# Regrouping of the attention queries: group sizes, the split around the expert phase, the full-precision group and the schedule of max pairs

A Trainium2 kernel in raw Bass, reviewed for correctness before it was run.

## The reference

~~~python
import numpy as np
import jax
import jax.numpy as jnp
def _softmax(x, axis=-1):
    return jax.nn.softmax(x, axis=axis)
def _gelu(x):
    return jax.nn.gelu(x, approximate=True)
def _silu(x):
    return jax.nn.silu(x)
def _sigmoid(x):
    return jax.nn.sigmoid(x)
def _layernorm(x, axis=-1, eps=1e-05):
    m = jnp.mean(x, axis=axis, keepdims=True)
    v = jnp.var(x, axis=axis, keepdims=True)
    return (x - m) / jnp.sqrt(v + eps)
def _scatter_add(tgt, idx, src, axis=0):
    return tgt.at[idx].add(src)
def _segment_sum(src, seg, n):
    return jax.ops.segment_sum(src, seg, n)
kernel_name = 'mk_prb_d1_jaxref_r8_4bef2e'
def setup_inputs(seed: int=0):
    np.random.seed(seed)
    _w = jnp.asarray
    def _L0_attn_setup():
        import jax, jax.numpy as jnp
        import numpy as np
        N_HEAD = 16
        HEAD_SIZE = 128
        EMBED = 128
        MULTI_HEAD_SIZE = HEAD_SIZE // N_HEAD
        B, S = (4, 256)
        key = jax.random.key(seed)
        k1, k2, k3, k4 = jax.random.split(key, 4)
        x = jax.random.normal(k1, (B, S, EMBED), dtype=jnp.float32)
        w_qkv = jax.random.normal(k2, (3 * HEAD_SIZE, EMBED), dtype=jnp.float32) * 0.02
        w_proj = jax.random.normal(k3, (EMBED, HEAD_SIZE), dtype=jnp.float32) * 0.02
        b_proj = jax.random.normal(k4, (EMBED,), dtype=jnp.float32) * 0.02
        return {'x': x, 'w_qkv': w_qkv, 'w_proj': w_proj, 'b_proj': b_proj}
    _L0_attn_in = _L0_attn_setup()
    def _L0_ffn_setup():
        import jax, jax.numpy as jnp
        import numpy as np
        D_IN, D_H, D_OUT = (128, 128, 128)
        D_MOE = 512
        N_EXPERTS = 8
        TOP_K = 2
        key = jax.random.key(seed)
        ks = jax.random.split(key, 10)
        s = lambda d: 1.0 / np.sqrt(d)
        x = jax.random.normal(ks[0], (2, 256, D_IN), dtype=jnp.float32)
        W_in = jax.random.normal(ks[1], (D_IN, D_H), dtype=jnp.float32) * s(D_IN)
        b_in = jnp.zeros((D_H,), jnp.float32)
        W_gate = jax.random.normal(ks[2], (D_H, N_EXPERTS), dtype=jnp.float32) * s(D_H)
        b_gate = jnp.zeros((N_EXPERTS,), jnp.float32)
        W1 = jax.random.normal(ks[3], (N_EXPERTS, D_H, D_MOE), dtype=jnp.float32) * s(D_H)
        b1 = jnp.zeros((N_EXPERTS, D_MOE), jnp.float32)
        W2 = jax.random.normal(ks[4], (N_EXPERTS, D_MOE, D_H), dtype=jnp.float32) * s(D_MOE)
        b2 = jnp.zeros((N_EXPERTS, D_H), jnp.float32)
        W_out = jax.random.normal(ks[5], (D_H, D_OUT), dtype=jnp.float32) * s(D_H)
        b_out = jnp.zeros((D_OUT,), jnp.float32)
        return {'x': x, 'W_in': W_in, 'b_in': b_in, 'W_gate': W_gate, 'b_gate': b_gate, 'W1': W1, 'b1': b1, 'W2': W2, 'b2': b2, 'W_out': W_out, 'b_out': b_out}
    _L0_ffn_in = _L0_ffn_setup()
    _d = {'L0_attn_x': _L0_attn_in['x'], 'L0_attn_w_qkv': _L0_attn_in['w_qkv'], 'L0_attn_w_proj': _L0_attn_in['w_proj'], 'L0_attn_b_proj': _L0_attn_in['b_proj'], 'L0_ffn_W_in': _L0_ffn_in['W_in'], 'L0_ffn_b_in': _L0_ffn_in['b_in'], 'L0_ffn_W_gate': _L0_ffn_in['W_gate'], 'L0_ffn_b_gate': _L0_ffn_in['b_gate'], 'L0_ffn_W1': _L0_ffn_in['W1'], 'L0_ffn_b1': _L0_ffn_in['b1'], 'L0_ffn_W2': _L0_ffn_in['W2'], 'L0_ffn_b2': _L0_ffn_in['b2'], 'L0_ffn_W_out': _L0_ffn_in['W_out'], 'L0_ffn_b_out': _L0_ffn_in['b_out']}
    _x0 = _d['L0_attn_x']
    _d['L0_attn_x'] = jax.random.normal(jax.random.fold_in(jax.random.key(seed), 1), (1, 2048, 128), dtype=_x0.dtype)
    del _x0
    return _d
def reference(L0_attn_x, L0_attn_w_qkv, L0_attn_w_proj, L0_attn_b_proj, L0_ffn_W_in, L0_ffn_b_in, L0_ffn_W_gate, L0_ffn_b_gate, L0_ffn_W1, L0_ffn_b1, L0_ffn_W2, L0_ffn_b2, L0_ffn_W_out, L0_ffn_b_out):
    def _L0_attn_ref(x, w_qkv, w_proj, b_proj):
        import jax, jax.numpy as jnp
        import numpy as np
        N_HEAD = 16
        HEAD_SIZE = 128
        EMBED = 128
        MULTI_HEAD_SIZE = HEAD_SIZE // N_HEAD
        B, S = (4, 256)
        qkv = jnp.einsum('bse,he->bsh', x, w_qkv)
        q, k, v = jnp.split(qkv, 3, axis=-1)
        scale = 1.0 / np.sqrt(MULTI_HEAD_SIZE).astype(np.float32)
        scores = jnp.einsum('bqh,bkh->bqk', q, k) * scale
        probs = jax.nn.softmax(scores, axis=-1)
        out = jnp.einsum('bqk,bkh->bqh', probs, v)
        Bn, Sn, H = out.shape
        out = jnp.swapaxes(out, 1, 2).reshape(Bn, Sn, H)
        out = jnp.einsum('bsh,eh->bse', out, w_proj) + b_proj
        return out
    def _L0_ffn_ref(x, W_in, b_in, W_gate, b_gate, W1, b1, W2, b2, W_out, b_out):
        import jax, jax.numpy as jnp
        import numpy as np
        D_IN, D_H, D_OUT = (128, 128, 128)
        D_MOE = 512
        N_EXPERTS = 8
        TOP_K = 2
        B, S, _ = x.shape
        h = x @ W_in + b_in
        t = h.reshape(B * S, -1)
        logits = t @ W_gate + b_gate
        probs = jax.nn.softmax(logits, axis=-1)
        topv, topi = jax.lax.top_k(probs, TOP_K)
        topv = topv / jnp.sum(topv, axis=-1, keepdims=True)
        route = jnp.zeros_like(probs).at[jnp.arange(t.shape[0])[:, None], topi].set(topv)
        mid = jax.nn.relu(jnp.einsum('nd,edh->neh', t, W1) + b1)
        eout = jnp.einsum('neh,ehd->ned', mid, W2) + b2
        moe_out = jnp.einsum('ne,ned->nd', route, eout)
        out = moe_out.reshape(B, S, -1) @ W_out + b_out
        return out
    x = L0_attn_x
    xn = _layernorm(x, axis=-1)
    x = x + _L0_attn_ref(xn, L0_attn_w_qkv, L0_attn_w_proj, L0_attn_b_proj) + _L0_ffn_ref(xn, L0_ffn_W_in, L0_ffn_b_in, L0_ffn_W_gate, L0_ffn_b_gate, L0_ffn_W1, L0_ffn_b1, L0_ffn_W2, L0_ffn_b2, L0_ffn_W_out, L0_ffn_b_out)
    return x
_drawn_inputs = setup_inputs
def setup_inputs(seed=0):
    import zlib
    import numpy as np
    out = dict(_drawn_inputs(seed))
    spreads = {'L0_ffn_b_in': (0.0, 0.1),
     'L0_ffn_b_gate': (0.0, 0.1),
     'L0_ffn_b1': (0.0, 0.492),
     'L0_ffn_b2': (0.0, 0.356),
     'L0_ffn_b_out': (0.0, 0.1)}
    factors = {'L0_attn_w_qkv': 8.0, 'L0_attn_w_proj': 8.0, 'L0_attn_b_proj': 8.994}
    for name, (base, spread) in spreads.items():
        noise = np.random.default_rng([zlib.crc32(name.encode()), seed]).standard_normal(out[name].shape)
        drawn = base * np.exp(spread * noise) if base else spread * noise
        out[name] = jnp.asarray(drawn.astype(out[name].dtype))
    for name, factor in factors.items():
        out[name] = (out[name] * factor).astype(out[name].dtype)
    return out
~~~

## The kernel before

This version passed the check below.

Parts that the change does not touch are left out, as marked.

~~~python
import concourse.bass as bass
from concourse import mybir
from contextlib import ExitStack
FP32 = mybir.dt.float32
FP32R = mybir.dt.float32r
I32 = mybir.dt.int32
ALU = mybir.AluOpType
ACT = mybir.ActivationFunctionType
AX = mybir.AxisListType
def attention_moe_kernel(nc, x, w_qkv, w_proj, b_proj, w_in, b_in, w_gate, b_gate,
                         w1, b1, w2, b2, w_out, b_out, out):
    P = 128
    S, D = x.shape[1], x.shape[2]
    NT = S // P
    NE, _, DM = w1.shape
    HC = DM // P
    BK = 512
    NR = S // BK
    TB = BK // P
    TOPK = 2
    SL = P
    MT = (TOPK * S + NE * (SL - 1)) // SL
    MS = MT + 1
    ER = 2 * DM + D + HC
    HW = D + NE
    HEADS = 16
    SCALE = 1.0 / float(D // HEADS) ** 0.5
    EPS = 1e-5
    LOWEST = -3.0e38
    GROUPS = [(0, 256), (256, 256), (512, 512), (1024, 512), (1536, 256), (1792, 256)]
    PRE = 3
    WHOLE = 0
    PAIR_STEP = [[4, 5, 5, 6], [1, 2, 2, 3, 3, 4, 4, 5], [1, 2, 4, 5, 7, 8, 10, 11], [1, 4, 7, 10], [1, 2, 3, 4], []]
    NG = len(GROUPS)
    SIZE = [n for _, n in GROUPS]
    CH = [BK // n for n in SIZE]
    STEPS = [NT // c for c in CH]
    FIRST = [sum(STEPS[:g]) for g in range(NG + 1)]
    TILES = [n // P for n in SIZE]
    PAIRS = [2 * t for t in TILES]
    FIRST_PAIR = [sum(PAIRS[:g]) for g in range(NG + 1)]
    ROUNDS = [t // 2 for t in TILES]
    FIRST_ROUND = [sum(ROUNDS[:g]) for g in range(NG + 1)]
    BASE_B = FIRST[PRE]
    LAST = FIRST[NG]
    PLAIN = FIRST[WHOLE]
    BY_DVE = [2, 2, 3, 3]
    NORMED = [sum(BY_DVE[:r + 1]) for r in range(NR)]
    def group_of(i):
        return max(g for g in range(NG) if FIRST[g] <= i)
    def pairs_at(g, k):
        return [m for m, at in enumerate(PAIR_STEP[g]) if at == k]
    def weighed_at(s):
        return [j for j in range(NT) if 5 + (13 * (j + 1)) // 8 == s]
    BLOCK_AT = {12: 0, 21: 1, 25: 2}
    ctx = ExitStack()
    with ctx:
        def sb(name, shape, dt=FP32):
            return ctx.enter_context(nc.sbuf_tensor(name, shape, dt))
        def sem(name):
            return ctx.enter_context(nc.semaphore(name))
        def raw(ap):
            return ap.bitcast(FP32)
        slots_in = nc.dram_tensor("slots_in", (MT * SL, D), FP32, kind="Internal").ap()
        slots_out = nc.dram_tensor("slots_out", (MT * SL, D), FP32, kind="Internal").ap()
        x_sb = sb("x_sb", [P, NT, D])
        xn = sb("xn", [P, NT, D])
        xn_hi = sb("xn_hi", [P, NT, D], FP32R)
        xn_lo = sb("xn_lo", [P, NT, D], FP32R)
        xnT_hi = sb("xnT_hi", [P, S], FP32R)
        xnT_lo = sb("xnT_lo", [P, S], FP32R)
        hl = sb("hl", [P, NT, HW])
        q_hi = sb("q_hi", [P, 2, BK], FP32R)
        q_lo = sb("q_lo", [P, 2, BK], FP32R)
        pf = sb("pf", [P, 3, BK])
        ph = sb("ph", [P, 3, BK], FP32R)
        pl = sb("pl", [P, 3, BK], FP32R)
        ut = sb("ut", [P, BK])
        o_sb = sb("o_sb", [P, 2, 2, D])
        wtab = sb("wtab", [P, NE, ER])
        wst = sb("wst", [P, 4, ER])
        mid = sb("mid", [P, 2, HC, SL])
        xg = sb("xg", [P, 8, D])
        xgT = sb("xgT", [P, 2, SL])
        y_sb = sb("y_sb", [P, 4, D])
        cT = sb("cT", [P, BK])
        ident = sb("ident", [P, HW])
        less0 = sb("less0", [P, P])
        tri = sb("tri", [P, P])
        ones = sb("ones", [P, P])
        w_raw = sb("w_raw", [P, 4, D])
        wdiff = sb("wdiff", [P, 3, D])
        w_in_raw = sb("w_in_raw", [P, D])
        b1_raw = sb("b1_raw", [NE * HC, P])
        winT = sb("winT", [P, D])
        mm_hi = sb("mm_hi", [P, D], FP32R)
        mm_lo = sb("mm_lo", [P, D], FP32R)
        hw_hi = sb("hw_hi", [P, HW], FP32R)
        hw_lo = sb("hw_lo", [P, HW], FP32R)
        wvT = sb("wvT", [P, D + 2])
        wpT = sb("wpT", [P, D])
        wo_sb = sb("wo_sb", [P, D])
        bsum = sb("bsum", [P, 2, D])
        bg_sb = sb("bg_sb", [P, NE])
        stats = sb("stats", [P, NT, 6])
        mv = sb("mv", [P, NT, 2])
        veps = sb("veps", [P, NT])
        std = sb("std", [P, NT])
        rstd = sb("rstd", [P, NT])
        newton = sb("newton", [P, NT])
        nmr = sb("nmr", [P, NT])
        part_max = sb("part_max", [P, 2, TB, 2])
        neg_max = sb("neg_max", [P, 2, TB])
        rinv = sb("rinv", [P, 2, 2])
        lg = sb("lg", [P, NT, NE])
        eq = sb("eq", [P, NT, NE])
        choice = sb("choice", [P, TOPK, NT, NE])
        slot_f = sb("slot_f", [P, TOPK, NT])
        both = sb("both", [P, NT, NE])
        desc = sb("desc", [P, NE])
        first_tile = sb("first_tile", [P, NE, NT])
        tot = sb("tot", [P, NE, NT])
        cum = sb("cum", [P, NE, NT])
        thr = sb("thr", [P, NT])
        over = sb("over", [P, NE, NT])
        tiles_e = sb("tiles_e", [P, NE])
        tiles_c = sb("tiles_c", [P, NE])
        tiles_x = sb("tiles_x", [P, NE])
        tile_no = sb("tile_no", [P, MS])
        cmp = sb("cmp", [P, MS, NE])
        texp_f = sb("texp_f", [P, MS])
        texp = sb("texp", [P, MS], I32)
        top1 = sb("top1", [P, NT])
        top2 = sb("top2", [P, NT])
        pick = sb("pick", [P, NT])
        gap = sb("gap", [P, NT])
        e2 = sb("e2", [P, NT])
        den = sb("den", [P, NT])
        gate1 = sb("gate1", [P, NT])
        gate2 = sb("gate2", [P, NT])
        slots = sb("slots", [P, TOPK, NT], I32)
        zero = wst[:, :, :].rearrange("p a n -> p (a n)")[:, 0:16 * D]
        z = wtab[:, 0:4, :].rearrange("p e n -> p (e n)")[:, 0:NT * TOPK * D].rearrange("p (j c d) -> p j c d", c=TOPK, d=D)
        ps = ctx.enter_context(nc.psum_tensor("ps", [P, 8, BK], FP32))
        MX, UB, MA, MB = 3, 5, 6, 7
        Z = {n: sem(n) for n in """
            qkv_loaded w_loaded b1_loaded wlate_loaded tab_loaded consts ones_ready zero_ready zeroed ln_link ln_std_in std_ready ln_bias_ready
            xn_ready xn_act_ready wdiff_ready wT_done wT_copied mm_lo_ready hw_done hw_hi_ready hw_lo_ready
            xT_done xT_hi xT_lo xnn_hi_ready xnn_lo_ready x_biased
            hl_done hl_ready route_link gap_ready e2_ready both_ready prefix_done prefix_read slots_ready experts_ready gates_ready
            scattered
            q_done q_hi_ready q_lo_ready max_done max_read neg_max_ready row_done row_ready
            st_done ph_done pf_done lo_done pv_done ut_copied out_done rinv_link o_ready proj_done x_added
            staged xgT_done xgT_ready l1_done mid_act_ready mid_dve_ready y_done y_ready
            z_weighed c_ready cT_done cT_copied wo_done moe_added stored
            """.split()}
        s_x = [sem(f"x_loaded{r}") for r in range(NR)]
        s_xg = [sem(f"xg_loaded{r}") for r in range(8)]
        s_y = [sem(f"y_stored{r}") for r in range(4)]
        s_z = [sem(f"z_loaded{j}") for j in range(NT)]
        def st_bank(i):
            return i % 3 if i < BASE_B else (i - BASE_B + 2) % 3
        def keys(i):
            g = group_of(i)
            k = i - FIRST[g]
            return [CH[g] * k + h for h in range(CH[g])]
        def cols(g, h):
            return slice(SIZE[g] * h, SIZE[g] * (h + 1))
        def pair_bank(g, m):
            return 2 + 2 * (m % 2) if g == 0 else MX
        def hl_banks(r):
            b = 4 if r == 0 else 0
            return ps[:, b:b + 2, 0:2 * HW].rearrange("p b (j n) -> p b j n", n=HW)
        def y_bank(t):
            return UB if t % 2 == 0 else MB
        block = ctx.enter_context(nc.Block())
        @block.sync
        def _(sp):
            xv = x.rearrange("o (p j) e -> p (o j) e", p=P)
            for r in range(NR):
                sp.dma_start(x_sb[:, TB * r:TB * (r + 1), :], xv[:, TB * r:TB * (r + 1), :]).then_inc(s_x[r], 16)
            def rows(v, n):
                return v.rearrange("(a n) -> a n", a=1).to_broadcast([P, n])
            sp.dma_start(b1_raw[:, :], b1.rearrange("e (c p) -> (e c) p", p=P)).then_inc(Z["b1_loaded"], 16)
            sp.dma_start(bg_sb[:, :], rows(b_gate, NE)).then_inc(Z["b1_loaded"], 16)
            sp.dma_start(bsum[:, 0, :], rows(b_proj, D)).then_inc(Z["wlate_loaded"], 16)
            sp.dma_start(bsum[:, 1, :], rows(b_out, D)).then_inc(Z["wlate_loaded"], 16)
            sp.dma_start(wo_sb[:, :], w_out).then_inc(Z["wlate_loaded"], 16)
            RZ = MT * SL // P
            zv = slots_in.rearrange("(p r) d -> p (r d)", p=P)
            sp.wait_ge(Z["zero_ready"], 1)
            sp.wait_ge(Z["w_loaded"], 16 * 4)
            sp.wait_ge(Z["b1_loaded"], 16 * 2)
            for a in range(0, RZ, 16):
                b = min(a + 16, RZ)
                sp.dma_start(zv[:, a * D:b * D], zero[:, 0:(b - a) * D]).then_inc(Z["zeroed"], 16)
            for e in range(NE):
                sp.dma_start(wtab[:, e, 0:DM], w1[e]).then_inc(Z["tab_loaded"], 16)
                sp.dma_start(wtab[:, e, DM:2 * DM].rearrange("p (c d) -> p c d", d=D),
                             w2[e].rearrange("(c p) d -> p c d", p=P)).then_inc(Z["tab_loaded"], 16)
            sp.dma_start(wtab[:, :, 2 * DM:2 * DM + D], b2.rearrange("(a e) d -> a e d", a=1).to_broadcast([P, NE, D])
                         ).then_inc(Z["tab_loaded"], 16)
            xg_src = slots_in.rearrange("(t p) d -> t p d", p=P)
            y_dst = slots_out.rearrange("(t p) d -> t p d", p=P)
            def load_xg(t):
                if t >= 8:
                    sp.wait_ge(Z["xgT_done"], t - 7)
                sp.dma_start(xg[:, t % 8, :], xg_src[t]).then_inc(s_xg[t % 8], 16)
            def store_y(t):
                sp.wait_ge(Z["y_ready"], t + 1)
                sp.dma_start(y_dst[t], y_sb[:, t % 4, :]).then_inc(s_y[t % 4], 16)
            sp.wait_ge(Z["scattered"], 16 * TOPK * NT)
            for t in range(8):
                load_xg(t)
            for t in range(MT):
                if 3 <= t < MT - 5:
                    load_xg(t + 5)
                store_y(t)
            ov = out.rearrange("o (p j) e -> p (o j) e", p=P)
            cuts = [TB * r for r in range(NR)] + [GROUPS[NG - 1][0] // P, NT]
            for a, b in zip(cuts, cuts[1:]):
                sp.wait_ge(Z["moe_added"], (b - 1) // TB + 1)
                sp.wait_ge(Z["x_added"], sum(q < P * b for q, _ in GROUPS))
                sp.dma_start(ov[:, a:b, :], x_sb[:, a:b, :]).then_inc(Z["stored"], 16)
            sp.wait_ge(Z["stored"], 16 * (NR + 1))
        @block.gpsimd
        def _(pool):
            pool.memset(ident[:, 0:P], 0.0).then_inc(Z["consts"], 1)
            pool.memset(xn[:, :, 0:1], 1.0).then_inc(Z["consts"], 1)
            pool.memset(wvT[:, D:D + 2], 0.0).then_inc(Z["consts"], 1)
            pool.wait_ge(Z["consts"], 3)
            pool.affine_select(out=ident[:, 0:P], in_=ident[:, 0:P], compare_op=ALU.not_equal, fill=1.0,
                               base=0, pattern=[[-1, P]], channel_multiplier=1).then_inc(Z["consts"], 1)
# ... lines 234 to 307 left out
        def _(act):
# ... lines 309 to 373 left out
            def beside(g, k):
                if k == 0 and g + 1 < NG:
                    q_high(g + 1)
                if k == 1 and g not in (0, PRE):
                    copy_u(g - 1)
            def before(g, k):
                if k == STEPS[g] - 1 and g + 1 < NG:
                    row(g + 1)
            for g in range(PRE):
                for k in range(STEPS[g]):
                    before(g, k)
# ... lines 385 to 402 left out
            xgT_copy(0)
            copy_u(PRE - 1)
            xgT_copy(1)
            mid_relu(0)
# ... lines 407 to 421 left out
            act.wait_ge(Z["gates_ready"], 1)
            for g in range(PRE, NG):
                for k in range(STEPS[g]):
                    s = FIRST[g] + k - BASE_B
# ... lines 426 to 436 left out
        def _(dve):
# ... lines 438 to 513 left out
            def add_out(g):
                first = GROUPS[g][0] // P
                at = x_sb[:, first:first + TILES[g], :]
                dve.wait_ge(Z["proj_done"], FIRST_ROUND[g + 1])
# ... lines 518 to 580 left out
            def tail(g, k):
                if k in (2, 4) and (k - 2) // 2 < ROUNDS[g - 1]:
                    scale_out(g - 1, (k - 2) // 2)
                if k == 1 + 2 * ROUNDS[g - 1]:
                    add_out(g - 1).then_inc(Z["x_added"], 1)
            for g in range(PRE):
                for k in range(STEPS[g]):
                    if FIRST[g] + k >= PLAIN:
                        low(FIRST[g] + k)
                    for m in pairs_at(g, k):
                        pair_max(g + 1, m)
                    if k == PAIR_STEP[g][-1]:
                        row_max(g + 1)
                    if k == 0:
# ... lines 595 to 618 left out
            for t in range(MT):
                if t + 1 < MT:
                    mid_relu(t + 1)
                if t == 0:
                    for r in range(ROUNDS[PRE - 1]):
                        scale_out(PRE - 1, r)
                if t == 1:
                    add_out(PRE - 1).then_inc(Z["x_added"], 1)
                y_add(t)
            def combine(j):
# ... lines 629 to 631 left out
            def moe_add(b):
                at = x_sb[:, TB * b:TB * (b + 1), :]
                dve.wait_ge(Z["wo_done"], b + 1)
                dve.wait_ge(Z["x_added"], min(NG - 1, sum(q < BK * (b + 1) for q, _ in GROUPS)))
                dve.tensor_tensor(at, ps[:, MX + 1, :].rearrange("p (j e) -> p j e", e=D), at, ALU.add).then_inc(Z["moe_added"], 1)
            for g in range(PRE, NG):
                for k in range(STEPS[g]):
                    i = FIRST[g] + k
                    s = i - BASE_B
                    low(i)
                    for m in pairs_at(g, k):
                        pair_max(g + 1, m)
                    if g + 1 < NG and k == PAIR_STEP[g][-1]:
                        row_max(g + 1)
                    if k == 0 and g + 1 < NG:
                        q_low(g + 1)
                    if g > PRE:
                        tail(g, k)
                    for j in weighed_at(s):
# ... lines 651 to 659 left out
        def _(pe):
# ... lines 661 to 698 left out
            def q_project(g):
                n = SIZE[g]
                p0 = GROUPS[g][0] // NT
                xq = [t[:, :].rearrange("e (j p) -> e j p", p=P)[:, :, p0:p0 + n // NT] for t in (xnT_hi, xnT_lo)]
                at = ps[:, MA, 0:n].rearrange("e (j p) -> e j p", j=NT)
# ... lines 704 to 759 left out
            def values(i):
                g = group_of(i)
                first, final = i == FIRST[g], i == FIRST[g + 1] - 1
                dst = ps[:, UB, 0:SIZE[g]]
                if first and g == PRE:
                    pe.wait_ge(Z["y_ready"], MT)
                elif first and g > 0:
                    pe.wait_ge(Z["ut_copied"], g)
                if g < WHOLE:
                    pe.wait_ge(Z["pf_done"], i + 1)
                    for h, c in enumerate(keys(i)):
# ... lines 771 to 774 left out
                pe.wait_ge(Z["ph_done"], i - PLAIN + 1)
                if g == WHOLE:
                    pe.wait_ge(Z["xnn_lo_ready"], keys(i)[-1] // TB + 1)
                for h, c in enumerate(keys(i)):
# ... lines 779 to 785 left out
            def out_rows(g, r):
                n = FIRST_ROUND[g] + r
                pe.wait_ge(Z["ut_copied"], g + 1)
                if n >= 1:
                    pe.wait_ge(Z["o_ready"], n)
                if g == PRE - 1:
                    pe.wait_ge(Z["row_ready"], PRE + 1)
                else:
                    pe.wait_ge(Z["q_lo_ready"], min(NG, g + 3))
# ... lines 795 to 798 left out
            def project(g, r):
                n = FIRST_ROUND[g] + r
                pe.wait_ge(Z["o_ready"], n + 1)
                if r == 0:
                    pe.wait_ge(Z["x_added"], g)
                    if g == 0:
                        pe.wait_ge(Z["prefix_read"], 1)
                    if g == PRE:
                        pe.wait_ge(Z["y_ready"], MT)
                for k in range(2):
# ... lines 809 to 817 left out
            def beside(g, k):
                if k == 0 and g + 1 < NG:
                    n = FIRST_ROUND[g] if g == PRE else FIRST_ROUND[max(g - 1, 0)]
                    if n > 0:
                        pe.wait_ge(Z["o_ready"], n)
                    q_project(g + 1)
                for m in pairs_at(g, k):
                    if m == 0:
                        pe.wait_ge(Z["q_hi_ready"], g + 2)
                    if g > PRE:
                        pe.wait_ge(Z["moe_added"], 1)
                    pair(g + 1, m)
# ... lines 830 to 834 left out
            def after(g, k):
                for r in range(ROUNDS[g - 1]):
                    if k == 2 + 2 * r:
                        out_rows(g - 1, r)
                    if k == 3 + 2 * r:
                        project(g - 1, r)
            for g in range(PRE):
                for k in range(STEPS[g]):
                    i = FIRST[g] + k
# ... lines 844 to 852 left out
            def xg_transpose(t):
                pe.wait_ge(s_xg[t % 8], 16 * (t // 8 + 1))
                if t == 0:
                    pe.wait_ge(Z["max_read"], FIRST_PAIR[PRE + 1])
                else:
                    pe.wait_ge(Z["xgT_ready"], t)
# ... lines 859 to 872 left out
            def layer2(t):
                pe.wait_ge(Z["mid_act_ready"], t + 1)
                pe.wait_ge(Z["mid_dve_ready"], t + 1)
                if t == 0:
                    pe.wait_ge(Z["ut_copied"], PRE)
                elif t == 1:
                    pe.wait_ge(Z["x_added"], PRE)
                else:
                    pe.wait_ge(Z["y_ready"], t - 1)
# ... lines 882 to 890 left out
            for t in range(MT):
# ... lines 892 to 899 left out
                if t == 0:
                    for r in range(ROUNDS[PRE - 1]):
                        out_rows(PRE - 1, r)
                if t == 1:
                    for r in range(ROUNDS[PRE - 1]):
                        project(PRE - 1, r)
                layer2(t)
            def moe_transpose(b):
                pe.wait_ge(Z["c_ready"], TB * (b + 1))
                if b == 0:
                    pe.wait_ge(Z["max_read"], FIRST_PAIR[PRE + 2])
                else:
                    pe.wait_ge(Z["max_read"], FIRST_PAIR[NG])
# ... lines 913 to 915 left out
            def moe_project(b):
# ... lines 917 to 921 left out
                last.then_inc(Z["wo_done"], 1)
            for g in range(PRE, NG):
                for k in range(STEPS[g]):
                    i = FIRST[g] + k
# ... lines 926 to 937 left out
                    if s >= 2:
                        values(i - 2)
                    if g > PRE:
                        after(g, k)
            values(LAST - 2)
# ... lines 943 to 949 left out
_INS = ['L0_attn_x', 'L0_attn_w_qkv', 'L0_attn_w_proj', 'L0_attn_b_proj', 'L0_ffn_W_in', 'L0_ffn_b_in',
        'L0_ffn_W_gate', 'L0_ffn_b_gate', 'L0_ffn_W1', 'L0_ffn_b1', 'L0_ffn_W2', 'L0_ffn_b2', 'L0_ffn_W_out',
        'L0_ffn_b_out']
_OUTS = [((1, 2048, 128), 'float32')]
def kernel(**inputs):
# ... lines 955 to 960 left out
    for name in _INS:
        a = _np.ascontiguousarray(inputs[name])
        arrays[f"in_{name}_dram"] = a
        args.append(nc.dram_tensor(f"in_{name}_dram", a.shape, _mybir.dt.from_np(a.dtype), kind="ExternalInput").ap())
    for i, (shape, dtype) in enumerate(_OUTS):
        dt = _mybir.dt.from_np(_np.dtype(dtype))
        args.append(nc.dram_tensor(f"out_{i}_dram", shape, dt, kind="ExternalOutput").ap())
# ... lines 968 to 971 left out
~~~

## The change

The change regroups the 2048 queries from six groups into five (256, 512, 512, 512, 256), so that more steps run at the full 512-column width. Two groups now run before the expert phase and three after it. The first group multiplies its unsplit fp32 probabilities instead of hi/lo halves, which relieves VectorE at the start. `PAIR_STEP` is rewritten so that each group still computes the row maxima of the next group beside its own steps.

~~~diff
--- before.py
+++ after.py
@@ -26,12 +26,12 @@
     HEADS = 16
     SCALE = 1.0 / float(D // HEADS) ** 0.5
     EPS = 1e-5
     LOWEST = -3.0e38
-    GROUPS = [(0, 256), (256, 256), (512, 512), (1024, 512), (1536, 256), (1792, 256)]
-    PRE = 3
-    WHOLE = 0
-    PAIR_STEP = [[4, 5, 5, 6], [1, 2, 2, 3, 3, 4, 4, 5], [1, 2, 4, 5, 7, 8, 10, 11], [1, 4, 7, 10], [1, 2, 3, 4], []]
+    GROUPS = [(0, 256), (256, 512), (768, 512), (1280, 512), (1792, 256)]
+    PRE = 2
+    WHOLE = 1
+    PAIR_STEP = [[3, 3, 4, 4, 5, 5, 6, 6], [1, 3, 5, 7, 9, 10, 11, 12], [1, 3, 5, 7, 9, 10, 11, 12], [1, 4, 7, 10], []]
     NG = len(GROUPS)
     SIZE = [n for _, n in GROUPS]
     CH = [BK // n for n in SIZE]
     STEPS = [NT // c for c in CH]
~~~

## The check

The check is the build for the chip, then a run in the instruction-level simulator with its race detector on. The run must end, and the outputs must be finite and agree with the reference within bounds. The ways it can end:

A. it passes
B. a data race: two accesses to the same memory (SBUF, PSUM or DRAM) that nothing orders, a PSUM bank conflict among them
C. a semaphore race: a wait that different increments can meet, or an increment or clear that is not ordered with a wait and can change what the wait sees
D. deadlock or hang: instructions wait on each other for ever, whether the build finds the cycle, the simulator stops, or the run times out
E. NaN or inf turns up in an output or on the way
F. wrong values: finite, but they differ from the reference by more than the check allows
G. a read of memory that was never written or still holds another tile's data, or an access out of bounds
H. the build refuses the kernel: no space, an operand or instruction that the hardware rules do not allow, or a check of the builder such as low-precision accumulation
I. the chip stops the program with an error

## The review, before the run

**New tables.** `STEPS` is 8,16,16,16,8 and `FIRST` is 0,8,24,40,56,64. `PAIRS` is 4,8,8,8,4 and `FIRST_PAIR` is 0,4,12,20,28,32. `ROUNDS` is 1,2,2,2,1. `BASE_B` becomes 24 and `PLAIN` becomes 8. Counted from `s = i - BASE_B`, group 2 is s=0..15, group 3 is s=16..31 and group 4 is s=32..39. `BLOCK_AT = {12: 0, 21: 1, 25: 2}` is unchanged. Its keys must be values of `s`, since no k reaches 21.

**Bank MX (3), pairs against MoE transposes: least trust.** Past group 0, `pair_bank` returns `MX`. `moe_transpose` keeps clear of pairs with `pe.wait_ge(Z["max_read"], FIRST_PAIR[NG])` for blocks 1 and 2.
- Before: the last group's pairs ran at k=1..4 of group 4, s=17..20. All 32 were issued when block 1 came at s=21.
- After: the last group's pairs run beside group 3 at k=1,4,7,10, which is s=17,20,23,26. At s=21 only 30 pairs have been issued.
- PE runs its stream in order. It waits for `max_read` 32 while the pairs that would produce counts 31 and 32 stand later in the same stream. VectorE then stops in `pair_max` for the pair at s=23. Nothing can free either engine.

**Block 0.** It waits for `FIRST_PAIR[PRE + 2]` = 28. The 28th pair is now at k=12, the same step as block 0; before, the last was at k=10. This is safe only if the omitted loop body calls `beside` before `moe_transpose`. The other order would stop PE already at s=12.

**`x_added` against `moe_add`.** The wait is `min(NG - 1, sum(q < BK * (b + 1) ...))`.
- Block 0 needs 2. Groups 0 and 1 are both added by t=1 of the expert loop.
- Block 1 needs 3. `add_out(2)` is at k=5 of group 3, s=21, just in time.
- Block 2 needs 4, because group 3 starts at 1280 < 1536. `add_out(3)` is in `tail(4, 5)`, s=37. A block 2 handled soon after s=25 makes VectorE wait on its own later increment. Before, the fourth addition came at s=21. This is a second wait that cannot be met, independent of the first.

**Checked and found safe, as far as the shown lines go.**
- `PAIR_STEP` row lengths 8,8,8,4,0 match the next groups' `PAIRS`. Doubled steps already existed.
- `st_bank`: steps 23 and 24 now both take bank 2, where the old sequence continued without a repeat. The expert phase lies between them, and `layer2(0)` waits `ut_copied` for PRE groups, so step 23's scores should have been consumed.
- `weighed_at` spans s=6..31, inside the 40 steps.
- `tail`: two rounds at k=2,4 and the add at k=5 fit 16 and 8 steps.
- `out_rows`: group 0 needs `q_lo_ready` 3, given by `q_low(2)` at k=0 of group 1. Group 1 needs `row_ready` 3, issued at that group's last step.
- Output cuts are 0,4,8,12,14,16: five stores, matching `16 * (NR + 1)`.
- `q_project`: 512 columns fit one bank. `p0` is 16, 48, 80, 112, all whole.
- SBUF shapes do not change, so space is not at risk.

**Less certain.** `WHOLE = 1` activates the `pf_done` branch of `values`, which was dead before. PE now reads `pf` directly in group 0, so ScalarE must wait for the PE product before reusing one of the three `pf` slots. That code is not shown, though `PLAIN` appears consistently in the shown waits. A slip there would be a race early in the run. Numerics should only improve, since group 0 uses unsplit fp32.

Chances: A 4%, B 6%, C 1%, D 85%, E 0.5%, F 1.5%, G 0.5%, H 1%, I 0.5%.

Forecast: D

## The result

The version deadlocked.

~~~text
DeadlockException: Deadlock detected!
simulate(): machine quiescent with 37 timeline(s) still parked — deadlock:
  core 0 I-1439: parked on SemWait { wait: SyncWait { sync_type: semaphore, id: 169, ant_name: Some("cT_done"), wait_mode: sem_ge_imm, wait_value: Some(2), wait_reg: None }, receive_overhead_ns: 4 }
  core 0 I-2151: parked on SemWait { wait: SyncWait { sync_type: semaphore, id: 157, ant_name: Some("proj_done"), wait_mode: sem_ge_imm, wait_value: Some(5), wait_reg: None }, receive_overhead_ns: 7 }
  core 0 I-2153: parked on DeviceAcquire { device: Engine { engine: DVE, component: WAIT_STAGE }, role: OTHER, parts: DeviceParts { mask: 65535, mode: 0 } }
  core 0 I-2155: parked on DeviceAcquire { device: Engine { engine: DVE, component: WAIT_STAGE }, role: OTHER, parts: DeviceParts { mask: 65535, mode: 0 } }
  core 0 I-2157: parked on DeviceAcquire { device: Engine { engine: DVE, component: WAIT_STAGE }, role: OTHER, parts: DeviceParts { mask: 65535, mode: 0 } }
  core 0 I-2159: parked on DeviceAcquire { device: Engine { engine: DVE, component: WAIT_STAGE }, role: OTHER, parts: DeviceParts { mask: 65535, mode: 0 } }
  core 0 I-237: parked on SemWait { wait: SyncWait { sync_type: semaphore, id: 172, ant_name: Some("moe_added"), wait_mode: sem_ge_imm, wait_value: Some(2), wait_reg: None }, receive_overhead_ns: 0 }
  core 0 I-3705: parked on DeviceAcquire { device: Engine { engine: PE, component: WAIT_STAGE }, role: OTHER, parts: DeviceParts { mask: 65535, mode: 0 } }
  core 0 I-3705: parked on SemWait { wait: SyncWait { sync_type: semaphore, id: 144, ant_name: Some("max_read"), wait_mode: sem_ge_imm, wait_value: Some(32), wait_reg: None }, receive_overhead_ns: 29 }
  core 0 I-3706: parked on DeviceAcquire { device: Engine { engine: PE, component: WAIT_STAGE }, role: OTHER, parts: DeviceParts { mask: 65535, mode: 0 } }
  core 0 I-3707: parked on DeviceAcquire { device: Engine { engine: PE, component: WAIT_STAGE }, role: OTHER, parts: DeviceParts { mask: 65535, mode: 0 } }
  core 0 I-3708: parked on DeviceAcquire { device: Engine { engine: PE, component: WAIT_STAGE }, role: OTHER, parts: DeviceParts { mask: 65535, mode: 0 } }
  core 0 I-3710: parked on DeviceAcquire { device: Engine { engine: PE, component: WAIT_STAGE }, role: OTHER, parts: DeviceParts { mask: 65535, mode: 0 } }
  core 0 I-3711: parked on DeviceAcquire { device: Engine { engine: PE, component: WAIT_STAGE }, role: OTHER, parts: DeviceParts { mask: 65535, mode: 0 } }
[cut]
~~~

## The repair

A later version passed the same check. Against the failing version:

~~~diff
--- before.py
+++ after.py
@@ -46,19 +46,19 @@
     PLAIN = FIRST[WHOLE]
     BY_DVE = [2, 2, 3, 3]
     NORMED = [sum(BY_DVE[:r + 1]) for r in range(NR)]
     def group_of(i):
         return max(g for g in range(NG) if FIRST[g] <= i)
     def pairs_at(g, k):
         return [m for m, at in enumerate(PAIR_STEP[g]) if at == k]
     def weighed_at(s):
         return [j for j in range(NT) if 5 + (13 * (j + 1)) // 8 == s]
-    BLOCK_AT = {12: 0, 21: 1, 25: 2}
+    BLOCK_AT = {13: 0, 28: 1, 37: 2}
     ctx = ExitStack()
     with ctx:
         def sb(name, shape, dt=FP32):
             return ctx.enter_context(nc.sbuf_tensor(name, shape, dt))
         def sem(name):
             return ctx.enter_context(nc.semaphore(name))
         def raw(ap):
             return ap.bitcast(FP32)
         slots_in = nc.dram_tensor("slots_in", (MT * SL, D), FP32, kind="Internal").ap()
~~~

## Why

The new grouping moved the last group's max pairs later. `BLOCK_AT = {12: 0, 21: 1, 25: 2}`, which places the MoE blocks among those steps, kept its old numbers. No printed line reads `BLOCK_AT`. That its keys are the step number `s = i - BASE_B` is inferred, and the parked waits agree with it.

**Code order on PE, new tables.** `FIRST` is 0, 8, 24, 40, 56, 64 and `BASE_B` is 24, so group 3 covers s=16 to 31. `FIRST_PAIR` is 0, 4, 12, 20, 28, 32. Group 4's four pairs are issued beside group 3 at k=1, 4, 7, 10, which is s=17, 20, 23, 26. Block 1 comes at s=21, when 28 + 2 = 30 pairs have been issued. There `moe_transpose(1)` executes `pe.wait_ge(Z["max_read"], FIRST_PAIR[NG])`, a wait for 32. The pairs behind counts 31 and 32 stand later in the same PE stream. The message shows this wait: `max_read`, `wait_value: Some(32)`.

**Code order on VectorE.** VectorE stops before it reaches those pairs. At s=21, `tail(3, 5)` calls `add_out(2)`, which waits for `proj_done` at `FIRST_ROUND[3]` = 5. Among the `add_out` waits (1, 3, 5, 7, 8) only this one has that value, and the message prints it. Its producer is `project(2, 1)`, called by `after(3, 5)` at `k == 3 + 2 * r` with r=1. `after(g, k)` ends PE's loop body, so it follows the block 1 transpose of the same step. PE therefore waits for reads that VectorE performs at s=23 and s=26, while VectorE at s=21 waits for a projection behind PE's wait. Even without VectorE's stop, PE would wait for pairs it has yet to issue.

The other parked waits fit. `cT_done` 2 is a consumer of block 1's transpose, judging by the name. `moe_added` 2 is the sync engine's wait for the second output cut. Block 0 had finished: PE passes `pe.wait_ge(Z["moe_added"], 1)` at s=17, before it can reach s=21.

**Why the old version ran.** Its last group's pairs were issued beside group 4 at k=1 to 4, s=17 to 20. All 32 preceded block 1 at s=21.

**The repair.** One line changes, to `BLOCK_AT = {13: 0, 28: 1, 37: 2}`.
- `28: 1` removes the reported deadlock. The last pair is issued at s=26, so the wait for 32 now follows all its producers. `project(2, 1)` at s=21 also precedes it. No wait was weakened, so this cures the ordering and does not silence the check.
- `37: 2` moves block 2, which could not stay at 25. At s=25 only 31 pairs have been issued, so block 2 would meet the same `max_read` wait. Block 2's `moe_add` also needs `x_added` = min(4, 4) = 4. The fourth addition is `add_out(3)` in `tail(4, 5)`, s = 32 + 5 = 37. Before, that addition fell at s=21. At s=25 VectorE could wait on its own later increment. The failing run never reached this second stall, so it is not run.
- `13: 0` has nothing to do with the reported deadlock, since block 0, placed at 12, had finished in the failing run. It adds one step after the 28th pair, which is issued at s=12.

**Not settled.** It is not run whether block 0 could stay at 12, or whether block 1 could come one or two steps earlier. The exact place of `moe_add` inside VectorE's step is inferred. That `37: 2` passes fits `tail` coming before it.

## On a chip

The chip would hang as well: the waits are ordinary semaphore waits whose increments lie behind them in the engines' own streams, so no timing can release them. This rests on the code's order and on the Trainium skill's page "Debugging Trainium Hangs", which names unsatisfiable semaphore waits as a cause of hangs and says that an execute which outlives the timeout ends in `NRT_TIMEOUT` or status 1204; no chip run is shown.

## The review in hindsight

The review named the letter and the cause. The deciding step was to recount the pairs at the unchanged block step: "At s=21 only 30 pairs have been issued", against a wait for 32 in PE's own stream. It also found block 2's need for the fourth `x_added` at s=37, the very step the repair uses.

One detail is wrong: "VectorE then stops in `pair_max` for the pair at s=23." The message shows VectorE at `proj_done` 5, which is `add_out(2)` at s=21. The review had called that addition "just in time" without checking what it waits for. `dve.wait_ge(Z["proj_done"], FIRST_ROUND[g + 1])` gives 5. `project(2, 1)` comes from `after(3, 5)`, last in PE's step and so behind the block 1 wait. Checking this would have shown the two-engine cycle at s=21, two steps before the stop that the review named.

The doubt about block 0 sharing s=12 with the 28th pair was fairly left open. The run shows that block 0 went through.

## What to carry to other kernels

When loop groups or a schedule table change, recompute every other table keyed by step number, including those the change leaves alone. For each wait on a total count, find the step in which the last increment is issued. If that increment, or an instruction it depends on, comes later in the waiting engine's own stream, nothing can release the wait. Within one step, follow the order of calls in each engine's body, since a producer placed last in the step is held back by any unmet wait placed before it on the same engine.
